# A change to a kernel

A Trainium2 kernel in raw Bass. Each change is traced through the code before it is run; then its result is given, and at the end why.

## The inputs

From the reference program:

~~~python
kernel_name = 'mk_macaron_d1_jaxref_r4_7a5e9a'
_drawn_inputs = setup_inputs
def setup_inputs(seed: int=0):
    np.random.seed(seed)
    _w = jnp.asarray
    def _L0_attn_setup():
        import jax, jax.numpy as jnp
        import numpy as np
        DIM = 256
        NUM_HEADS = 16
        DIM_HEAD = DIM // NUM_HEADS
        def _softmax(logits, axis=-1):
            logits = logits - jnp.max(logits, axis=axis, keepdims=True)
            e = jnp.exp(logits)
            return e / jnp.sum(e, axis=axis, keepdims=True)
        key = jax.random.key(seed)
        kx, kq, kk, kv, ko = jax.random.split(key, 5)
        s = 1.0 / np.sqrt(DIM)
        return {'x': jax.random.normal(kx, (4, 512, DIM), dtype=jnp.float32), 'Wq': jax.random.uniform(kq, (DIM, DIM), jnp.float32, -s, s), 'Wk': jax.random.uniform(kk, (DIM, DIM), jnp.float32, -s, s), 'Wv': jax.random.uniform(kv, (DIM, DIM), jnp.float32, -s, s), 'Wo': jax.random.uniform(ko, (DIM, DIM), jnp.float32, -s, s)}
    _L0_attn_in = _L0_attn_setup()
    def _L0_ffn_setup():
        import jax, jax.numpy as jnp
        import numpy as np
        BLOCK = 16
        _GRID = jnp.array([0.0, 0.5, 1.0, 1.5, 2.0, 3.0, 4.0, 6.0], dtype=jnp.float32)
        _MID = jnp.array([0.25, 0.75, 1.25, 1.75, 2.5, 3.5, 5.0], dtype=jnp.float32)
        def fp4_quant_dequant(x):
            shape = x.shape
            xb = x.reshape(shape[:-1] + (shape[-1] // BLOCK, BLOCK))
            scale = jnp.max(jnp.abs(xb), axis=-1, keepdims=True) / 6.0
            scale = jnp.maximum(scale, jnp.float32(1e-12))
            xn = xb / scale
            idx = jnp.searchsorted(_MID, jnp.abs(xn))
            q = _GRID[idx] * jnp.sign(xn) * scale
            return q.reshape(shape)
        def fp4_linear(x, w):
            xq = fp4_quant_dequant(x)
            wq = fp4_quant_dequant(w)
            return jnp.einsum('bsk,nk->bsn', xq, wq)
        key = jax.random.key(seed)
        k1, k2, k3, k4 = jax.random.split(key, 4)
        H, I = (256, 704)
        x = jax.random.normal(k1, (4, 1024, H), dtype=jnp.float32)
        w_gate = jax.random.normal(k2, (I, H), dtype=jnp.float32) * 0.02
        w_up = jax.random.normal(k3, (I, H), dtype=jnp.float32) * 0.02
        w_down = jax.random.normal(k4, (H, I), dtype=jnp.float32) * 0.02
        return {'x': x, 'w_gate': w_gate, 'w_up': w_up, 'w_down': w_down}
    _L0_ffn_in = _L0_ffn_setup()
    _d = {'L0_attn_x': _L0_attn_in['x'], 'L0_attn_Wq': _L0_attn_in['Wq'], 'L0_attn_Wk': _L0_attn_in['Wk'], 'L0_attn_Wv': _L0_attn_in['Wv'], 'L0_attn_Wo': _L0_attn_in['Wo'], 'L0_ffn_w_gate': _L0_ffn_in['w_gate'], 'L0_ffn_w_up': _L0_ffn_in['w_up'], 'L0_ffn_w_down': _L0_ffn_in['w_down']}
    _x0 = _d['L0_attn_x']
    _d['L0_attn_x'] = jax.random.normal(jax.random.fold_in(jax.random.key(seed), 1), (8, 1024, 256), dtype=_x0.dtype)
    del _x0
    return _d
def setup_inputs(seed=0):
    import zlib
    import numpy as np
    out = dict(_drawn_inputs(seed))
    spreads = {}
    factors = {'L0_attn_Wq': 5.036, 'L0_attn_Wk': 4.892}
    for name, (base, spread) in spreads.items():
        noise = np.random.default_rng([zlib.crc32(name.encode()), seed]).standard_normal(out[name].shape)
        drawn = base * np.exp(spread * noise) if base else spread * noise
        out[name] = jnp.asarray(drawn.astype(out[name].dtype))
    for name, factor in factors.items():
        out[name] = (out[name] * factor).astype(out[name].dtype)
    return out
~~~

## The kernel

This version passes the check below. Parts that the changes do not touch are left out, as marked.

~~~python
import numpy as np
import concourse.bass as bass
from concourse import mybir
from contextlib import ExitStack
F32 = mybir.dt.float32
BF16 = mybir.dt.bfloat16
F32R = mybir.dt.float32r
U32 = mybir.dt.uint32
ALU = mybir.AluOpType
ACT = mybir.ActivationFunctionType
AX = mybir.AxisListType
P = 128
BATCH, SEQ, DIM = 8, 1024, 256
HIDDEN = 704
HEADS, DH = 16, 16
ROWS = BATCH * SEQ
TILES = ROWS // P
SEQ_TILES = SEQ // P
KD = DIM // P
KH = -(-HIDDEN // P)
LAST_H = HIDDEN - (KH - 1) * P
BLK = 16
NB_D, NB_H = DIM // BLK, HIDDEN // BLK
EPS = 1e-5
CHUNK = 512
HALF_H = HIDDEN // 2
EXPONENT_BITS = 0x7F800000
HALF_MANTISSA = 0x00400000
MAGIC_SCALE = float(2 ** 22)
MAGIC_FLOOR = 1.5 * MAGIC_SCALE
TIE_DOWN = 1.0 + 2.0 ** -22
SCALE_MIN = 1e-12
GROUP = 4
GROUPS = HEADS // GROUP
STACK = 6 * DH
STACK_MAX = STACK + 2
VCOLS = DH + 1
VPAD = 32
RING = 4
MASKED = -1.0e30
def flat(ap):
    return ap.rearrange("p o c -> p (o c)")
def blocks(ap):
    return ap.rearrange("p (b i) -> p b i", i=BLK)
def spread(ap, n=BLK):
    return ap.unsqueeze(2).broadcast_to([ap.shape[0], ap.shape[1], n])
def passes(a, b):
    return (a[0], b[0]), (a[0], b[1]), (a[1], b[0])
def build(nc, x_in, wq_in, wk_in, wv_in, wo_in, wg_in, wu_in, wd_in, y_out):
    V, S, G, T = nc.vector, nc.scalar, nc.gpsimd, nc.tensor
    top = ExitStack()
    with top:
        def sem(name):
            return top.enter_context(nc.semaphore(name))
        def sb(ctx, name, shape, dt):
            return ctx.enter_context(nc.sbuf_tensor(name, shape, dt))
        bank = [top.enter_context(nc.psum_tensor(f"bank{i}", [P, CHUNK], F32)) for i in range(4)]
        wide = [top.enter_context(nc.psum_tensor(f"wide{i}", [P, 2, CHUNK], F32)) for i in range(2)]
        xs = sb(top, "xs", [P, TILES, DIM], F32)
        def split_weight(ctx, name, shape):
            return [sb(ctx, f"{name}_{part}", shape, F32R) for part in ("hi", "lo")]
        wguT = split_weight(top, "wguT", [P, KD, 2 * HIDDEN])
        wdT = split_weight(top, "wdT", [P, KH, DIM])
        woT = split_weight(top, "woT", [P, KD, DIM])
        ident = sb(top, "ident", [P, P], F32)
        neg_ident = sb(top, "neg_ident", [P, P], F32R)
        ident_bf = sb(top, "ident_bf", [P, P], BF16)
        mask_qk = sb(top, "mask_qk", [P, GROUP, P], BF16)
        mask_kq = sb(top, "mask_kq", [P, P], BF16)
        relu_bias = sb(top, "relu_bias", [P, 1], F32)
        minus_half = sb(top, "minus_half", [P, 4], F32)
        eps_tile = sb(top, "eps_tile", [P, 4], F32)
        def group_buffers(ctx, r):
            return (sb(ctx, f"q_stack{r}", [P, GROUP, SEQ], BF16), sb(ctx, f"k_stack{r}", [P, GROUP, SEQ], BF16),
                    sb(ctx, f"v_group{r}", [P, SEQ_TILES, GROUP, VCOLS], F32))
        ring = [group_buffers(top, 0)]
        until_qkv = top.enter_context(ExitStack())
        wqkvT = split_weight(until_qkv, "wqkvT", [P, 3, KD, DIM])
        qk_parts = [nc.dram_tensor(f"{n}_parts", [3, DIM, ROWS], BF16, kind="Internal").ap() for n in "qk"]
        v_ones = nc.dram_tensor("v_ones", [TILES, P, HEADS, VCOLS], F32, kind="Internal").ap()
        max_rows = nc.dram_tensor("max_rows", [BATCH * GROUPS, 2, GROUP * SEQ], BF16, kind="Internal").ap()
        attn_rows = nc.dram_tensor("attn_rows", [ROWS, DIM], F32, kind="Internal").ap()
# ... lines 83 to 85 left out
        with ExitStack() as ctx:
# ... lines 87 to 89 left out
            WN = KH * DIM
# ... lines 91 to 118 left out
            W_BANKS = 4
            fours = [turns[i:i + 4] for i in range(0, len(turns), 4)]
            def place(q, slot, cols, rows):
                return bank[q % W_BANKS][0:cols, slot * P:slot * P + rows]
            with nc.Block() as block:
# ... lines 124 to 137 left out
                        sp.dma_start(xs[:, t, :], x_view[:, t, :]).then_inc(x_loaded[b], 16)
                @block.gpsimd
                def _(pool):
                    G.memset(ident[:], 0.0).then_inc(consts, 1)
                    G.memset(mask_qk[:], 0.0).then_inc(consts, 1)
                    G.memset(mask_kq[:], 0.0).then_inc(consts, 1)
                    G.memset(relu_bias[:], -MAGIC_FLOOR).then_inc(consts, 1)
                    G.memset(minus_half[:], -0.5).then_inc(consts, 1)
                    G.memset(eps_tile[:], EPS).then_inc(consts, 1)
                    pool.wait_ge(consts, 6)
                    G.affine_select(out=ident[:], in_=ident[:], compare_op=ALU.not_equal, fill=1.0, base=0,
                                    pattern=[[-1, P]], channel_multiplier=1).then_inc(consts, 1)
                    G.affine_select(out=mask_qk[:], in_=mask_qk[:], compare_op=ALU.is_ge, fill=MASKED, base=0,
                                    pattern=[[0, GROUP], [-1, P]], channel_multiplier=1).then_inc(consts, 1)
                    G.affine_select(out=mask_kq[:], in_=mask_kq[:], compare_op=ALU.is_ge, fill=MASKED, base=0,
                                    pattern=[[1, P]], channel_multiplier=-1).then_inc(consts, 1)
                    pool.wait_ge(consts, 7)
                    G.tensor_copy(ident_bf[:], ident[:]).then_inc(consts, 1)
                    def over_scale(w):
                        n = sizes[w]
                        pool.wait_ge(w_rec, w + 1)
                        G.tensor_tensor(blocks(vv[:, w, :n]), blocks(flat_raw[w]), spread(rec[:, w, :n // BLK]),
                                        ALU.mult).then_inc(w_over, 1)
                    def times_scale(w):
                        n = sizes[w]
                        pool.wait_ge(w_fp4, w + 1)
                        G.tensor_tensor(blocks(flat_raw[w]), blocks(vv[:, w, :n]), spread(neg_scale[:, w, :n // BLK]),
                                        ALU.mult).then_inc(w_ready, 1)
# ... lines 166 to 172 left out
                def _(dve):
                    V.memset(raw[0][:, KH - 1, :], 0.0)
                    V.memset(raw[1][:, KH - 1, :], 0.0).then_inc(zeroed, 1)
                    dve.wait_ge(consts, 7)
                    V.tensor_scalar(neg_ident[:], ident[:], -1.0, None, ALU.mult).then_inc(negated, 1)
                    steps = 0
                    def scale(w):
                        nonlocal steps
                        nb = sizes[w] // BLK
                        dve.wait_ge(w_loaded[w], 32 if w < 2 else 16)
                        V.tensor_reduce(amax[:, w, :nb], blocks(flat_raw[w]), AX.X, ALU.max,
                                        apply_absolute_value=True).then_inc(w_step, 1)
                        dve.wait_ge(w_step, steps + 1)
                        V.tensor_scalar(dscale[:, w, :nb], amax[:, w, :nb], TIE_DOWN / 6.0, SCALE_MIN * TIE_DOWN,
                                        ALU.mult, ALU.max).then_inc(w_step, 1)
                        V.tensor_scalar(neg_scale[:, w, :nb], amax[:, w, :nb], -1.0 / 6.0, -SCALE_MIN, ALU.mult,
                                        ALU.min).then_inc(w_step, 1)
# ... lines 190 to 192 left out
                    def fp4(w):
# ... lines 194 to 198 left out
                        dve.wait_ge(w_step, steps + 1)
                        V.tensor_scalar(m, m, 1.5, MAGIC_SCALE, ALU.max, ALU.mult).then_inc(w_step, 1)
                        dve.wait_ge(w_step, steps + 2)
                        V.tensor_tensor(u, m, v, ALU.add).then_inc(w_step, 1)
                        dve.wait_ge(w_step, steps + 3)
                        V.tensor_tensor(v, m, u, ALU.subtract).then_inc(w_fp4, 1)
# ... lines 205 to 213 left out
                def _(pe):
                    pe.wait_ge(consts, 10)
                    def transposes(q):
                        w = fours[q][0][0]
                        if w < 3:
                            pe.wait_ge(w_ready, w + 1)
                        else:
                            pe.wait_ge(w_loaded[3], 64)
                        if q >= W_BANKS:
                            pe.wait_ge(w_lo, q - W_BANKS + 1)
                        for slot, (_, src, _, cols, rows) in enumerate(fours[q]):
                            last = T.matmul(place(q, slot, cols, rows), src, ident[0:rows, 0:rows], is_transpose=True,
                                            start=slot == 0, stop=True, skip_group_check=True)
                        last.then_inc(w_tp, 1)
                    def less_high(q):
                        pe.wait_ge(w_hi, q + 1)
                        for slot, (_, _, dst, cols, rows) in enumerate(fours[q]):
                            last = T.matmul(place(q, slot, cols, rows), neg_ident[0:cols, 0:cols], dst[0], start=False,
                                            stop=True, skip_group_check=True)
                        last.then_inc(w_rest, 1)
# ... lines 234 to 240 left out
                def _(act):
                    def copy(q, part, ready, copied):
                        act.wait_ge(ready, q + 1)
                        for slot, (_, _, dst, cols, rows) in enumerate(fours[q]):
                            last = S.copy(dst[part], place(q, slot, cols, rows))
                        last.then_inc(copied, 1)
                    for q in range(len(fours)):
                        copy(q, 0, w_tp, w_hi)
                        if q:
                            copy(q - 1, 1, w_rest, w_lo)
                    copy(len(fours) - 1, 1, w_rest, w_lo)
# ... lines 252 to 255 left out
        def feed_forward(phase, store):
            base = phase * TILES
            s = ffn_sem
            AHEAD = 4
            with ExitStack() as ctx:
                def tmp(name, shape, dt=F32):
                    return sb(ctx, f"ffn{phase}_{name}", shape, dt)
# ... lines 263 to 276 left out
                HT_PIECES = [(0, P, slice(0, 4 * P), slice(0, 4 * P)),
                             (1, P, slice(0, P), slice(4 * P, 5 * P)),
                             (1, LAST_H, slice(P, 2 * P), slice(5 * P, 6 * P))]
                def x_tile(i):
                    return flat(xs[:, bass.ds(i, 1), :])
                def halves(ap):
                    return ap.rearrange("p (a b) -> p a b", a=2)
                def ok(i):
                    return not isinstance(i, int) or 0 <= i < TILES
                def done(eng, name, i):
                    if isinstance(i, int) and base + i < 0:
                        return
                    eng.wait_ge(s[name], i + (base + 1))
                def steps(eng, step, before=None, between=None):
                    first, last, unroll = AHEAD, TILES - AHEAD, 4
# ... lines 292 to 302 left out
                with nc.Block() as block:
                    @block.vector
                    def _(dve):
                        def step(i, par):
# ... lines 307 to 325 left out
                            if ok(i):
                                done(dve, "h", i)
                                V.tensor_reduce(amax_h[:], blocks(h[:]), AX.X, ALU.max,
                                                apply_absolute_value=True).then_inc(s["amax_h"], 1)
                            if ok(i - 4):
                                done(dve, "down", i - 4)
                                V.scalar_tensor_tensor(out=x_tile(i - 4), in0=down_ps[:, 0:DIM], scalar=0.5,
                                                       in1=x_tile(i - 4), op0=ALU.mult,
                                                       op1=ALU.add).then_inc(s["resid"], 1)
                            if ok(i):
                                done(dve, "amax_h", i)
                                V.tensor_scalar(dscale_h[:], amax_h[:], TIE_DOWN / 6.0, SCALE_MIN * TIE_DOWN,
                                                ALU.mult, ALU.max).then_inc(s["dscale_h"], 1)
                            if ok(i + 3):
                                done(dve, "rstd", i + 3)
# ... lines 341 to 350 left out
                            if ok(i + 3):
                                done(dve, "z", i + 3)
                                V.tensor_reduce(amax_z[:], blocks(z[:]), AX.X, ALU.max,
                                                apply_absolute_value=True).then_inc(s["amax_z"], 1)
                            if ok(i + 4):
                                V.bn_aggr(aggr[:], stats[:]).then_inc(s["aggr"], 1)
                            if ok(i + 3):
                                done(dve, "amax_z", i + 3)
                                V.tensor_scalar(dscale_z[:], amax_z[:], TIE_DOWN / 6.0, SCALE_MIN * TIE_DOWN,
                                                ALU.mult, ALU.max).then_inc(s["dscale_z"], 1)
                                done(dve, "xq", i + 1)
                                V.tensor_scalar(nscale_z[:, 1 - par, :], amax_z[:], -1.0 / 6.0, -SCALE_MIN,
# ... lines 363 to 365 left out
                            if ok(i - 1):
                                done(dve, "magic_h", i - 1)
                                V.scalar_tensor_tensor(out=u_h[:], in0=magic_h[:], scalar=MAGIC_FLOOR,
                                                       in1=v_h[:, 1 - par, :], op0=ALU.add,
                                                       op1=ALU.add).then_inc(s["u_h"], 1)
                            if ok(i + 2):
                                done(dve, "xT_hi", i + 2)
                                V.tensor_tensor(xT[1][:, par, :], xT_ps[:, 0:DIM], xT[0][:, par, :].bitcast(F32),
                                                ALU.subtract).then_inc(s["xT_lo"], 1)
                            if ok(i - 1):
                                done(dve, "hq", i - 2)
                                done(dve, "u_h", i - 1)
                                V.scalar_tensor_tensor(out=g_h[:], in0=magic_h[:], scalar=MAGIC_FLOOR, in1=u_h[:],
                                                       op0=ALU.add, op1=ALU.subtract).then_inc(s["g_h"], 1)
                            if ok(i + 3):
                                done(dve, "v_z", i + 3)
# ... lines 382 to 385 left out
                        def first_batch():
                            dve.wait_ge(x_loaded[0], 16)
                        def other_batches():
                            for b in range(1, BATCH):
                                dve.wait_ge(x_loaded[b], 16)
# ... lines 391 to 396 left out
                    def _(pool):
                        def step(i, par):
# ... lines 399 to 404 left out
                            if ok(i + 2):
                                done(pool, "v_z", i + 2)
                                done(pool, "magic_z", i + 2)
                                G.tensor_tensor(u_z[:], magic_z[:], v_z[:], ALU.add).then_inc(s["u_z"], 1)
                                done(pool, "u_z", i + 2)
                                G.tensor_tensor(g_z[:], magic_z[:], u_z[:], ALU.subtract).then_inc(s["g_z"], 1)
# ... lines 411 to 419 left out
                            if ok(i + 4):
                                done(pool, "aggr", i + 4)
                                G.tensor_tensor(eps_var[:], aggr[:, 1:2], eps_tile[:, 0:1],
                                                ALU.add).then_inc(s["eps"], 1)
                                done(pool, "z", i + 3)
                                done(pool, "eps", i + 4)
# ... lines 426 to 433 left out
                    def _(act):
                        def step(i, par):
                            if ok(i - 1):
                                done(act, "g_h", i - 2)
                                done(act, "exp_h", i - 1)
                                S.activation(magic_h[:], exp_h[:], ACT.Relu, bias=relu_bias[:],
                                             scale=MAGIC_SCALE).then_inc(s["magic_h"], 1)
                            if ok(i + 1):
                                done(act, "h", i)
# ... lines 443 to 462 left out
                    def _(pe):
                        def up_project(ps, w0, xbuf, name):
                            for a in range(2):
                                for k in range(KD):
                                    for n, (x, w) in enumerate(passes(xT, wguT)):
                                        last = T.matmul(ps[:, a, 0:HALF_H], x[:, xbuf, k * P:(k + 1) * P],
                                                        w[:, k, w0 + a * HALF_H:w0 + (a + 1) * HALF_H],
                                                        start=k == 0 and n == 0, stop=k == KD - 1 and n == 2)
                            last.then_inc(s[name], 1)
# ... lines 472 to 513 left out
                    if store:
                        @block.sync
                        def _(sp):
                            with sp.Fori(0, TILES // 2) as it:
                                sp.wait_ge(s["resid"], it * 2 + (base + 2))
                                sp.dma_start(y_view[:, bass.ds(it * 2, 2), :],
                                             xs[:, bass.ds(it * 2, 2), :]).then_inc(s["stored"], 16)
                            sp.wait_ge(s["stored"], 16 * (TILES // 2))
# ... lines 522 to 527 left out
        LOADS = 6 + 6 + 1
        def fill(sp, b, g):
            r = g % RING
            qs, ks, vs = ring[r]
# ... lines 532 to 547 left out
        def project_qkv():
            s = qkv_sem
            CT = CHUNK // P
            CHUNKS = ROWS // CHUNK
            with ExitStack() as ctx:
# ... lines 553 to 564 left out
                def done(eng, name, c):
                    if isinstance(c, int) and c < 0:
                        return
                    eng.wait_ge(s[name], c + 1)
                def part_done(eng, name, c, j, per):
                    if isinstance(c, int) and c < 0:
                        return
                    eng.wait_ge(s[name], c * per + (j + 1))
                def has(c):
                    return not isinstance(c, int) or 0 <= c < CHUNKS
                def chunks(eng, step, before_last=None):
                    for c in range(-2, 2):
                        step(c, c % 2, c // 2)
                    with eng.Fori(0, (CHUNKS - 4) // 2) as it:
                        for par in range(2):
                            step(it * 2 + (2 + par), par, it + 1)
                    if before_last:
                        before_last()
                    for c in range(CHUNKS - 2, CHUNKS):
                        step(c, c % 2, c // 2)
                def tile(c, t):
                    return flat(xs[:, bass.ds(c * CT + t, 1), :])
                with nc.Block() as block:
# ... lines 588 to 590 left out
                            def rests(js):
                                for j in js:
                                    part_done(dve, "lo", c - 2, j, 4)
                                    part_done(dve, "hi", c, j, 4)
                                    V.tensor_tensor(rest[:, par, j, :], qk_ps[j][:, :], parts[:, par, j, 0, :],
                                                    ALU.subtract).then_inc(s["rest"], 1)
# ... lines 597 to 628 left out
                    def _(pool):
                        def step(c, par, turn):
                            if has(c + 2):
                                done(pool, "aggr", c + 2)
                                G.tensor_tensor(eps_var[:], aggr[:, :, 1:2].rearrange("p t o -> p (t o)"),
                                                eps_tile[:, :], ALU.add).then_inc(s["eps"], 1)
                                done(pool, "z", c + 1)
                                done(pool, "eps", c + 2)
# ... lines 637 to 647 left out
                            def project_qk(js):
                                for j in js:
                                    part_done(pe, "rest", c - 1, j, 4)
                                    for k in range(KD):
                                        for n, (w, x) in enumerate(passes(wqkvT, zT)):
                                            last = T.matmul(qk_ps[j][:, :],
                                                            w[:, j // 2, k, (j % 2) * P:(j % 2 + 1) * P],
                                                            x[:, par, k, :], start=k == 0 and n == 0,
                                                            stop=k == KD - 1 and n == 2)
                                    last.then_inc(s["qk"], 1)
# ... lines 658 to 685 left out
                            def highs(js):
                                for j in js:
                                    part_done(act, "qk", c, j, 4)
                                    S.copy(parts[:, par, j, 0, :], qk_ps[j][:, :]).then_inc(s["hi"], 1)
# ... lines 690 to 728 left out
                        def fill_first():
                            assert SEQ // CHUNK <= CHUNKS - 4
                            for par in range(2):
                                sp.wait_ge(v_out[par], 16 * (CHUNKS // 2 - 2))
                                sp.wait_ge(parts_out[par], 64 * (CHUNKS // 2 - 2))
                            fill(sp, 0, 0)
# ... lines 735 to 738 left out
        def attention():
            s = att_sem
            NG = BATCH * GROUPS
            STEPS = [(0, t) for t in range(4)] + [(1, t) for t in range(8)]
            NS = len(STEPS)
            widths = [CHUNK - max(0, t - 4 * j) * P for j, t in STEPS]
            UNITS = []
# ... lines 746 to 750 left out
            NU = len(UNITS)
            MAX_STEP = 7
# ... lines 753 to 758 left out
            EARLY = sum(len(units_of[i]) for i in range(MAX_STEP, NS))
            SLOTS = {0: (0, 0, 0, 0, 0), 1: (0, 1, 0, 0, 0), 2: (1, 0, 0, 1, 0), 3: (1, 0, 1, 0, 1), 4: (1, 1, 0, 1, 1),
                     5: (1, 1, 1, 1, 1)}
            TURN_OUT = {1: 1, 5: 0}
            BANKS = 3
            ENTRIES, plan = [], {}
            def enter(what):
                ENTRIES.append(what)
                return len(ENTRIES) - 1
# ... lines 768 to 777 left out
            NE = len(ENTRIES)
            assert NE == NU + 3 and NE % BANKS == 0
            bank_of = {what: e % BANKS for e, what in enumerate(ENTRIES)}
            FIRST = ([("unit", 0, u) for u in range(NU)] + [("unit", 1, u) for u in range(2)] + [("turn_max", 0)]
                     + [("unit", 1, u) for u in range(2, EARLY)])
            first_bank_of = {what: e % BANKS for e, what in enumerate(FIRST)}
            with ExitStack() as ctx:
                for r in range(1, RING):
                    ring.append(group_buffers(ctx, r))
                probs = sb(ctx, "probs", [P, 2, 2, 2, CHUNK], F32)
                part_max = sb(ctx, "part_max", [P, GROUP, SEQ_TILES, 2], F32)
                row_max = sb(ctx, "row_max", [P, GROUP * SEQ_TILES], F32)
                mT = sb(ctx, "mT", [GROUP * SEQ_TILES, 2, P], BF16)
                o_sb = sb(ctx, "o_sb", [P, CHUNK], F32)
                rl = sb(ctx, "rl", [P, 4, GROUP], F32)
                ao = sb(ctx, "ao", [P, 2, 4, GROUP * DH], F32)
                scores = wide
                o_ps, turn_ps = bank[0], bank[1:1 + BANKS]
                max_bank = turn_ps[bank_of["turn_max",]]
                pairs = (("scoresA", "probsA"), ("scoresB", "probsB"))
                def once(eng, name, n, k):
                    value = n + k
                    if isinstance(value, int) and value <= 0:
                        return
                    eng.wait_ge(s[name], value)
                def groups(eng, group):
                    for g in range(GROUPS):
                        group(0, g, False)
                    with eng.Fori(1, BATCH - 1) as b:
                        for g in range(GROUPS):
                            group(b, g, False)
                    for g in range(GROUPS):
                        group(BATCH - 1, g, True)
                LAST = (BATCH - 1, GROUPS - 1)
                def later(b, g, ahead, last):
                    if last and g + ahead >= GROUPS:
                        return None
                    return b + (g + ahead) // GROUPS, (g + ahead) % GROUPS
                def before(b, g):
                    if g:
                        return b, g - 1
                    return None if isinstance(b, int) and b == 0 else (b - 1, GROUPS - 1)
                with nc.Block() as block:
                    @block.sync
                    def _(sp):
                        def send_max(b, g):
                            r = g % RING
                            n = b * GROUPS + g
                            once(sp, "m_lo", n, 1)
                            once(sp, "m_hi", n, 1)
                            slot = max_rows[bass.ds(n, 1), :, :].rearrange("o a c -> (o a) c")
                            sp.dma_start(slot.rearrange("a (u q) -> u a q", q=P), mT[:, :, :]
                                         ).then_inc(s["m_stored"], 16)
                            sp.wait_ge(s["m_stored"], n * 16 + 16)
                            sp.dma_start(ring[r][0][STACK:STACK_MAX, :, :].rearrange("p h t -> p (h t)"), slot
                                         ).then_inc(max_loaded[r], 16)
                        def send_out(b, g, j):
                            n2 = (b * GROUPS + g) * 2 + j
                            once(sp, "ao", n2, 1)
                            rows = attn_rows[bass.ds(b * SEQ + j * CHUNK, CHUNK), g * GROUP * DH:(g + 1) * GROUP * DH]
                            sp.dma_start(rows.rearrange("(t p) c -> p t c", p=P), ao[:, j, :, :]
                                         ).then_inc(ao_stored[j], 16)
# ... lines 840 to 842 left out
                        def group(b, g, last):
                            n = b * GROUPS + g
                            prev, nxt = before(b, g), later(b, g, 3, last)
                            if nxt:
                                once(sp, "pv", n * NS, 0)
                                fill(sp, *nxt)
                            if prev:
                                send_out(*prev, 1)
                            send_out(b, g, 0)
                            nxt = later(b, g, 1, last)
                            if nxt:
                                send_max(*nxt)
# ... lines 855 to 858 left out
                    def loaded(eng, b, g):
                        eng.wait_ge(stack_loaded[g % RING], b * (16 * LOADS) + 16 * LOADS)
                    @block.tensor
                    def _(pe):
                        def bank_free(b, g, e):
                            e -= BANKS
                            while True:
# ... lines 866 to 878 left out
                                if kind == "turn_max" and later(b, g, 1, last):
                                    once(pe, "m_lo", n + 1, 1)
                                    return
                                if kind == "turn_out" and (which[0] == 0 or before(b, g)):
                                    once(pe, "ao", n * 2, 1 if which[0] == 0 else 0)
                                    return
                                e -= BANKS
                        def max_unit(b, g, u, ps):
                            qs, ks, _ = ring[g % RING]
                            h0, per, t, c, w = UNITS[u]
                            out = ps[:, 0:per * w].rearrange("p (h w) -> p h w", h=per)
                            for e in range(per):
                                mm = T.matmul(out[:, e, :], qs[0:STACK, h0 + e, t * P:(t + 1) * P],
                                              ks[0:STACK, h0 + e, c * CHUNK:c * CHUNK + w],
                                              start=e == 0, stop=True, skip_group_check=True)
                            if c == t // 4:
                                mm = T.matmul(out[:, :, w - P:w], ident_bf[:], mask_qk[:, 0:per, :], start=False,
                                              stop=True, skip_group_check=True)
                            mm.then_inc(s["smax"], 1)
                        def turn_max(b, g, ps):
                            once(pe, "mx", b * GROUPS + g, 1)
                            T.transpose(ps[0:GROUP * SEQ_TILES, 0:P], row_max[:], ident[:]).then_inc(s["mT"], 1)
                        def score_head(b, g, i, pair, e):
                            qs, ks, _ = ring[g % RING]
                            n = b * GROUPS + g
                            j, t = STEPS[i]
                            h = 2 * pair + e
                            if e == 0:
                                once(pe, pairs[pair][1], n * NS, i)
                            mm = T.matmul(scores[pair][:, e, 0:widths[i]], ks[0:STACK_MAX, h, t * P:(t + 1) * P],
                                          qs[0:STACK_MAX, h, (j + 1) * CHUNK - widths[i]:(j + 1) * CHUNK],
                                          start=True, stop=True)
                            if t >= 4 * j:
                                mm = T.matmul(scores[pair][:, e, 0:P], ident_bf[:], mask_kq[:], start=False, stop=True,
                                              skip_group_check=True)
                            if e == 1:
                                mm.then_inc(s[pairs[pair][0]], 1)
                        def values(b, g, i):
                            vs = ring[g % RING][2]
# ... lines 918 to 924 left out
                            for h in range(GROUP):
                                mm = T.matmul(o_ps[h * VPAD:h * VPAD + VCOLS, CHUNK - w:CHUNK], vs[:, t, h, :],
                                              probs[:, h // 2, i % 2, h % 2, 0:w],
                                              start=t == 0, stop=t == 4 * j + 3)
                            mm.then_inc(s["pv"], 1)
                        def turn_out(b, g, j, ps):
                            once(pe, "o_sb", (b * GROUPS + g) * 2, j + 1)
                            for t in range(4):
                                mm = T.transpose(ps[:, t * P:(t + 1) * P], o_sb[:, t * P:(t + 1) * P], ident[:])
                            mm.then_inc(s["oT"], 1)
                        loaded(pe, 0, 0)
                        for e, (kind, g, *which) in enumerate(FIRST):
# ... lines 937 to 979 left out
                    def _(act):
                        act.wait_ge(s["cleared"], 2)
                        def m_hi(b, g, ps):
                            n = b * GROUPS + g
                            once(act, "mT", n, 1)
                            if not (isinstance(n, int) and n == 0):
                                act.wait_ge(s["m_stored"], n * 16)
                            S.copy(mT[:, 0, :], ps[0:GROUP * SEQ_TILES, 0:P]).then_inc(s["m_hi"], 1)
                        def copy_out(b, g, j):
                            n = b * GROUPS + g
                            once(act, "pv", n * NS, (4, 12)[j])
                            once(act, "oT", n * 2, j)
                            S.copy(o_sb[:], o_ps[:, :]).then_inc(s["o_sb"], 1)
                        m_hi(0, 0, turn_ps[first_bank_of["turn_max", 0]])
                        def group(b, g, last):
                            n = b * GROUPS + g
                            prev, nxt = before(b, g), later(b, g, 1, last)
                            for i, w in enumerate(widths):
                                for pair, (sc, pr) in enumerate(pairs):
                                    once(act, sc, n * NS, i + 1)
                                    once(act, "pv", n * NS, i - 1)
                                    S.activation(probs[:, pair, i % 2, :, 0:w], scores[pair][:, :, 0:w], ACT.Exp,
                                                 scale=DH ** -0.5).then_inc(s[pr], 1)
                                if i == 0 and prev:
                                    copy_out(*prev, 1)
# ... lines 1005 to 1011 left out
                    def _(pool):
                        for r in range(RING):
                            G.memset(ring[r][1][STACK:STACK_MAX, :, :], -1.0).then_inc(s["filled"], 1)
                    @block.vector
                    def _(dve):
                        V.memset(part_max[:], MASKED).then_inc(s["cleared"], 1)
                        V.memset(o_ps[:, :], 0.0).then_inc(s["cleared"], 1)
                        dve.wait_ge(s["cleared"], 2)
                        def reduce_unit(b, g, u, ps):
                            n = b * GROUPS + g
                            h0, per, t, c, w = UNITS[u]
                            if u == 0:
                                once(dve, "mx", n, 0)
                            once(dve, "smax", n * NU, u + 1)
                            V.tensor_reduce(part_max[:, h0:h0 + per, t, c],
                                            ps[:, 0:per * w].rearrange("p (h w) -> p h w", h=per),
                                            AX.X, ALU.max).then_inc(s["reduced"], 1)
                        def finish_max(b, g):
                            n = b * GROUPS + g
                            once(dve, "reduced", n * NU, NU)
                            once(dve, "mT", n, 0)
                            V.tensor_reduce(row_max[:], part_max[:, :, :, :].rearrange("p h t c -> p (h t) c"),
                                            AX.X, ALU.max).then_inc(s["mx"], 1)
                        def m_lo(b, g, ps):
                            n = b * GROUPS + g
                            once(dve, "m_hi", n, 1)
                            V.tensor_tensor(mT[:, 1, :], ps[0:GROUP * SEQ_TILES, 0:P], mT[:, 0, :],
                                            ALU.subtract).then_inc(s["m_lo"], 1)
                        def sums(j):
                            return turn_ps[bank_of["turn_out", j]][:, :].rearrange("p (t h c) -> p t h c", t=4, h=GROUP)
                        def one_over(b, g, j):
                            n = b * GROUPS + g
                            once(dve, "ao", n * 2, j)
                            once(dve, "oT", n * 2, j + 1)
                            V.reciprocal(rl[:, :, :], sums(j)[:, :, :, DH:DH + 1].rearrange("p t h o -> p t (h o)")
                                         ).then_inc(s["rl"], 1)
                        def divide(b, g, j):
                            n = b * GROUPS + g
                            once(dve, "rl", n * 2, j + 1)
                            if not (isinstance(n, int) and n == 0):
                                dve.wait_ge(ao_stored[j], n * 16)
                            V.tensor_tensor(ao[:, j, :, :].rearrange("p t (h d) -> p t h d", h=GROUP),
                                            sums(j)[:, :, :, 0:DH],
                                            rl[:, :, :].unsqueeze(3).broadcast_to([P, 4, GROUP, DH]),
                                            ALU.mult).then_inc(s["ao"], 1)
                        for e, (kind, g, *which) in enumerate(FIRST):
                            if kind == "unit":
                                reduce_unit(0, g, *which, turn_ps[e % BANKS])
                            if (kind, g, *which) == ("unit", 0, NU - 1):
                                finish_max(0, 0)
                            if (kind, g, *which) == ("unit", 1, 3):
                                m_lo(0, 0, turn_ps[first_bank_of["turn_max", 0]])
                        def group(b, g, last):
                            prev, nxt = before(b, g), later(b, g, 1, last)
                            for i in range(NS):
                                units = [(later(b, g, ahead, last), u, turn_ps[bank_of["unit", ahead, u]])
                                         for ahead, u in units_of[i] if later(b, g, ahead, last)]
                                halves = {2: (prev, 1), 6: ((b, g), 0)}.get(i)
                                if i == MAX_STEP and nxt:
                                    finish_max(*nxt)
                                if i == MAX_STEP + 1 and nxt:
                                    m_lo(*nxt, max_bank)
                                if halves and halves[0]:
                                    one_over(*halves[0], halves[1])
                                for of, u, ps in units[:1]:
                                    reduce_unit(*of, u, ps)
                                if halves and halves[0]:
                                    divide(*halves[0], halves[1])
                                for of, u, ps in units[1:]:
                                    reduce_unit(*of, u, ps)
                        groups(dve, group)
                        one_over(*LAST, 1)
                        divide(*LAST, 1)
        out_sem = {n: sem(f"out_{n}") for n in "aT aT_hi aT_lo proj resid".split()}
        A_RING = 4
        a_loaded = [sem(f"a_loaded{i}") for i in range(A_RING)]
        def project_out():
            s = out_sem
            CT = CHUNK // P
            CHUNKS = ROWS // CHUNK
            with ExitStack() as ctx:
# ... lines 1093 to 1096 left out
                def done(eng, name, c):
                    if isinstance(c, int) and c < 0:
                        return
                    eng.wait_ge(s[name], c + 1)
                def has(c):
                    return not isinstance(c, int) or 0 <= c < CHUNKS
                def chunks(eng, step):
                    for c in range(-1, A_RING):
                        step(c, c % A_RING, c // A_RING)
                    with eng.Fori(1, CHUNKS // A_RING - 1) as turn:
                        for n in range(A_RING):
                            step(turn * A_RING + n, n, turn)
                    for c in range(CHUNKS - A_RING, CHUNKS):
                        step(c, c % A_RING, c // A_RING)
                with nc.Block() as block:
                    @block.sync
                    def _(sp):
                        def step(c, r, turn):
                            if has(c):
                                done(sp, "aT", c - A_RING)
                                sp.dma_start(a[:, r, :, :], attn_rows[bass.ds(c * CHUNK, CHUNK), :]
                                             .rearrange("(t p) c -> p t c", p=P)).then_inc(a_loaded[r], 16)
                        chunks(sp, step)
# ... lines 1120 to 1143 left out
                    def _(act):
                        def step(c, r, turn):
                            if has(c + 1):
                                buf = (r + 1) % 2
                                done(act, "proj", c - 1)
                                done(act, "aT", c + 1)
                                for k in range(KD):
                                    last = S.copy(aT[0][:, buf, k, :], aT_ps[buf][:, k, :])
                                last.then_inc(s["aT_hi"], 1)
                        chunks(act, step)
# ... lines 1154 to 1176 left out
_INS = ["L0_attn_x", "L0_attn_Wq", "L0_attn_Wk", "L0_attn_Wv", "L0_attn_Wo", "L0_ffn_w_gate", "L0_ffn_w_up",
        "L0_ffn_w_down"]
def kernel(**inputs):
# ... lines 1180 to 1185 left out
    for name in _INS:
        a = _np.ascontiguousarray(inputs[name])
        arrays[f"in_{name}"] = a
        args.append(nc.dram_tensor(f"in_{name}", a.shape, _mybir.dt.from_np(a.dtype), kind="ExternalInput").ap())
    shape = arrays["in_L0_attn_x"].shape
    args.append(nc.dram_tensor("out_y", shape, _mybir.dt.float32, kind="ExternalOutput").ap())
# ... lines 1192 to 1195 left out
~~~

## The check

Each version is built for the chip and then run in the instruction-level simulator with its race detector on. The run must end, and the outputs must be finite and agree with the reference within bounds. A version can fail by a data race, a semaphore race, a deadlock, NaN or inf, wrong values, a read of memory that it has not written, or a refusal by the build. The simulator fills memory that was never written with NaN and refuses most reads of bytes that still belong to an earlier tile.

## Change 1, to the kernel above

~~~diff
--- before.py
+++ after.py
@@ -65,7 +65,7 @@
         ident = sb(top, "ident", [P, P], F32)
         neg_ident = sb(top, "neg_ident", [P, P], F32R)
         ident_bf = sb(top, "ident_bf", [P, P], BF16)
-        mask_qk = sb(top, "mask_qk", [P, GROUP, P], BF16)
+        mask_qk = sb(top, "mask_qk", [P, CHUNK], F32)
         mask_kq = sb(top, "mask_kq", [P, P], BF16)
         relu_bias = sb(top, "relu_bias", [P, 1], F32)
         minus_half = sb(top, "minus_half", [P, 4], F32)
@@ -147,8 +147,8 @@
                     pool.wait_ge(consts, 6)
                     G.affine_select(out=ident[:], in_=ident[:], compare_op=ALU.not_equal, fill=1.0, base=0,
                                     pattern=[[-1, P]], channel_multiplier=1).then_inc(consts, 1)
-                    G.affine_select(out=mask_qk[:], in_=mask_qk[:], compare_op=ALU.is_ge, fill=MASKED, base=0,
-                                    pattern=[[0, GROUP], [-1, P]], channel_multiplier=1).then_inc(consts, 1)
+                    G.affine_select(out=mask_qk[:], in_=mask_qk[:], compare_op=ALU.is_ge, fill=MASKED, base=CHUNK - P,
+                                    pattern=[[-1, CHUNK]], channel_multiplier=1).then_inc(consts, 1)
                     G.affine_select(out=mask_kq[:], in_=mask_kq[:], compare_op=ALU.is_ge, fill=MASKED, base=0,
                                     pattern=[[1, P]], channel_multiplier=-1).then_inc(consts, 1)
                     pool.wait_ge(consts, 7)
@@ -890,10 +890,7 @@
                             for e in range(per):
                                 mm = T.matmul(out[:, e, :], qs[0:STACK, h0 + e, t * P:(t + 1) * P],
                                               ks[0:STACK, h0 + e, c * CHUNK:c * CHUNK + w],
-                                              start=e == 0, stop=True, skip_group_check=True)
-                            if c == t // 4:
-                                mm = T.matmul(out[:, :, w - P:w], ident_bf[:], mask_qk[:, 0:per, :], start=False,
-                                              stop=True, skip_group_check=True)
+                                              start=True, stop=True)
                             mm.then_inc(s["smax"], 1)
                         def turn_max(b, g, ps):
                             once(pe, "mx", b * GROUPS + g, 1)
@@ -1023,9 +1020,18 @@
                             if u == 0:
                                 once(dve, "mx", n, 0)
                             once(dve, "smax", n * NU, u + 1)
-                            V.tensor_reduce(part_max[:, h0:h0 + per, t, c],
-                                            ps[:, 0:per * w].rearrange("p (h w) -> p h w", h=per),
-                                            AX.X, ALU.max).then_inc(s["reduced"], 1)
+                            if c == t // 4:
+                                dve.nop(nofuse=True)
+                                for e in range(per):
+                                    last = V.tensor_tensor_reduce(
+                                        out=ps[:, e * w:(e + 1) * w], in0=ps[:, e * w:(e + 1) * w], in1=mask_qk[:, CHUNK - w:CHUNK],
+                                        scale=1.0, scalar=MASKED, op0=ALU.add, op1=ALU.max,
+                                        accum_out=part_max[:, h0 + e, t, c:c + 1])
+                            else:
+                                last = V.tensor_reduce(part_max[:, h0:h0 + per, t, c],
+                                                       ps[:, 0:per * w].rearrange("p (h w) -> p h w", h=per),
+                                                       AX.X, ALU.max)
+                            last.then_inc(s["reduced"], 1)
                         def finish_max(b, g):
                             n = b * GROUPS + g
                             once(dve, "reduced", n * NU, NU)
@@ -1069,15 +1075,17 @@
                                 halves = {2: (prev, 1), 6: ((b, g), 0)}.get(i)
                                 if i == MAX_STEP and nxt:
                                     finish_max(*nxt)
-                                if i == MAX_STEP + 1 and nxt:
-                                    m_lo(*nxt, max_bank)
                                 if halves and halves[0]:
                                     one_over(*halves[0], halves[1])
                                 for of, u, ps in units[:1]:
                                     reduce_unit(*of, u, ps)
                                 if halves and halves[0]:
                                     divide(*halves[0], halves[1])
-                                for of, u, ps in units[1:]:
+                                for of, u, ps in units[1:-1]:
+                                    reduce_unit(*of, u, ps)
+                                if i == MAX_STEP and nxt:
+                                    m_lo(*nxt, max_bank)
+                                for of, u, ps in units[1:][-1:]:
                                     reduce_unit(*of, u, ps)
                         groups(dve, group)
                         one_over(*LAST, 1)
~~~

### Trace

**Step 1. Inventory.**
- Hunk 1: `mask_qk` changes from [P, 4, 128] BF16 (1024 bytes per partition) to [P, 512] F32 (2048 bytes).
- Hunk 2: its `affine_select` gets `base=CHUNK - P` = 384 and `pattern=[[-1, CHUNK]]`. The `consts` increment stays.
- Hunk 3: in `max_unit`, every score matmul is `start=True`, and the mask matmul is gone. `smax` rides on the last score matmul.
- Hunk 4: in `reduce_unit`, diagonal units use a nop and `per` calls of `tensor_tensor_reduce`, in place on the `turn_ps` bank, with the accumulator going into `part_max`. Other units keep `tensor_reduce`. There is one `reduced` increment per unit.
- Hunk 5: in the vector `group`, `m_lo` moves from the start of step 8 to step 7, ahead of the last unit. `units[1:]` is split.

**Step 2. Bytes and first write of the mask.** Growth is 1 KiB per partition, so no total is formed. `G.memset(mask_qk[:], 0.0)` covers all 512 columns, and `pool.wait_ge(consts, 6)` stands before the select. Increments are still six memsets, three selects and one copy, which is the 10 that `pe.wait_ge(consts, 10)` needs. Does the new reader, the vector engine, see the finished mask? The select belongs to the setup block and the read to a later block. In addition the PE passes `consts` ≥ 10 before any weight transpose, and the work that follows rests on those transposes. The old PE reader in `attention` is replaced by a reader on the other side of the same block boundaries.

**Step 3. Mask geometry.** The select keeps 0 where 384 + p − c ≥ 0 and writes −1e30 elsewhere. The slice is `mask_qk[:, CHUNK - w:CHUNK]`, so local key k is c = 512 − w + k, and it is kept when k ≤ p + w − 128.
- w = 128: k ≤ p, the triangle over the whole piece.
- w = 256: k ≤ p + 128, so the first 128 keys are free and the triangle lies on the last 128.
- w = 512: k ≤ p + 384, the same picture.

The removed matmul placed its triangle at `w - P:w` with the same direction, so the result agrees. Every row keeps at least one key (p = 0, w = 128 keeps k = 0), so no row maximum is the fill.

**Step 4. Repeated `start=True` in one bank.** With per = 4 and w = 128, four matmuls write columns 0–127, 128–255, 256–383 and 384–511. The Trainium skill's PSUM page says that `first_mm` clears bits over the bank and not data. Could a cleared bit lose a sum? Nothing accumulates any more: the `start=False` matmul is removed and each output is a single pass. The earlier slices keep their data. Matmuls complete in order by the TensorE page, so `mm.then_inc(s["smax"], 1)` on the last covers all of them.

**Step 5. Operands of the new instruction.** in0 is PSUM F32 and in1 is SBUF F32, so only one tensor input is from PSUM. Output is PSUM F32, a 4-byte write. `accum_out` is `part_max[:, h0 + e, t, c:c + 1]`, [P, 1] F32 in SBUF. Shapes of in0, in1 and out are all [128, w]. The instruction computes score + mask, then a maximum seeded at −1e30. A score added to −1e30 in fp32 stays finite. The output overwrites exactly its input at the same addresses, so no shifted overlap arises.

**Step 6. Neighbours and waits of the new reduces.** The wait `once(dve, "smax", n * NU, u + 1)` stands before the nop, so the queue cannot pass it. For per = 4, calls e = 0..3 touch disjoint bank columns and disjoint `part_max` elements; no call reads another's result. Only the last carries `reduced`. Does that cover the first three accumulator writes? The skill's PSUM page gives the VectorE queue as strict FIFO, and the VectorE page's DRAIN rule concerns a dependent reader without a semaphore. Here the reader, `finish_max`, waits `once(dve, "reduced", n * NU, NU)`. The count stays one per unit, so NU per group still matches. The PE's reuse of the bank goes through `bank_free`, whose unit branch is left out; it now guards a writer as well as a reader, and the increment follows both.

**Step 7. `part_max` reuse.** The `u == 0` wait on `mx` stays ahead of both branches, so unit 0 of a later group cannot overwrite before the preceding `finish_max` has read. Unwritten future-key entries keep MASKED from the opening memset.

**Step 8. Does the split of `units` lose a unit?**
- Length 0: nothing.
- Length 1: `units[:1]` takes it; `units[1:-1]` and `units[1:][-1:]` are empty.
- Length 2: first, nothing, second.
- Length 4: 0, then 1 and 2, then 3.

Each runs once and in order.

**Step 9. `m_lo` earlier.** Its guard is `once(dve, "m_hi", n, 1)`, with the same values as before. Its bank is protected on the PE by `once(pe, "m_lo", n + 1, 1)`; an earlier read releases that sooner. `m_hi` waits on `m_stored` before writing `mT`, so the `mT[:, 1, :]` write is ordered after the old send.

**Step 10. Can the move close a cycle?** Only one order changes: the last unit of step 7 is now reduced after `m_lo` instead of before. A cycle needs `m_hi` to depend on that reduction. `finish_max` stays at the start of step 7, so `mx` is available. The PE then needs `turn_max` issued. With three banks, an entry waits for the one three positions back; `FIRST` shows the turn after units 0 and 1, with `m_lo` after unit 3, the last before the shared bank returns. If step 7 follows that shape, the turn waits only on entries older than the last unit. The ACT must also reach `m_hi`; its place and the PE plan are left out, so this cannot be closed fully. The opposite cycle, a unit in the turn's bank awaiting `m_lo`, is made less likely by the move.

**Step 11. Last trips.** At batch 7, g = 2, `later(…, 2, last)` is None and the units at step 7 are empty if they are two groups ahead, while `nxt` exists and `m_lo` still runs. At g = 3, `nxt` is None and neither `finish_max` nor `m_lo` runs, as intended. Counts match.

**Step 12. Weighing.** No printed line yields a fault. The mask geometry, PSUM bits, operand rules and semaphore counts all hold. The riskiest new access is the in-place PSUM write by the vector engine; the `smax` wait before it and the `reduced` increment on the last call close it. Remaining doubt lies with the moved `m_lo` wait against the unseen ACT and PE schedule, and with the builder's acceptance of the fused reduce. A pass is forecast.

Verdict before the run: it passes the check (chance of passing: 80 in 100).

### Result

The version passed the check.

## Why change 1 passed

A near version failed with a data race:

~~~text
RaceCondition: Single-core race (core 0)
WRITE(unused) without proper synchronization with prior op WRITE(unused) which is DVE instruction #1537, but this WRITE is only synchronized with DVE instructions through #1534.
Prior Instruction I-9070 : DVE TENSOR_TENSOR_REDUCE_ADD_MAX out=[dt.float32@unused_set+512:[[1024, 128], [1, 128]], dt.float32@part_max_set+16:[[64, 128], [1, 1]]] in=[dt.float32@bank1_set+128:[[512, 128], [1, 128]], dt.float32@mask_qk_set+384:[[512, 128], [1, 128]], -1000000000000000000000000000000, 1] isa_opcode=174 verify=True op_name=TENSOR_TENSOR_REDUCE_ADD_MAX rd1_en=True subdim=0 shape=CustomDveShape.TTSS imm2=0.0 row=1 perf_max=0 stateful=False 
[cut]
~~~

From that version to this one:

~~~diff
--- before.py
+++ after.py
@@ -791,5 +791,4 @@
                 o_sb = sb(ctx, "o_sb", [P, CHUNK], F32)
                 rl = sb(ctx, "rl", [P, 4, GROUP], F32)
-                unused = sb(ctx, "unused", [P, 2, CHUNK], F32)
                 ao = sb(ctx, "ao", [P, 2, 4, GROUP * DH], F32)
                 scores = wide
@@ -1026,5 +1025,5 @@
                                 for e in range(per):
                                     last = V.tensor_tensor_reduce(
-                                        out=unused[:, (u + e) % 2, 0:w], in0=ps[:, e * w:(e + 1) * w], in1=mask_qk[:, CHUNK - w:CHUNK],
+                                        out=ps[:, e * w:(e + 1) * w], in0=ps[:, e * w:(e + 1) * w], in1=mask_qk[:, CHUNK - w:CHUNK],
                                         scale=1.0, scalar=MASKED, op0=ALU.add, op1=ALU.max,
                                         accum_out=part_max[:, h0 + e, t, c:c + 1])
~~~

The easiest place to break is the discarded elementwise output of `tensor_tensor_reduce`. Up to four calls per diagonal unit issue back to back on the vector engine with no wait between them.

The line that keeps it right is `out=ps[:, e * w:(e + 1) * w]`. Each call writes over its own input slice, and the slices of one unit are disjoint. The unit's `once(dve, "smax", n * NU, u + 1)` orders these writes after the scores. `last.then_inc(s["reduced"], 1)` marks their end; how `bank_free` uses it for units is left out.

The near version wrote to `unused[:, (u + e) % 2, 0:w]`, only two slots. Its message names I-9070, which writes `unused_set+512` (slot 1) and `part_max_set+16` from `bank1_set+128`. At 16 `part_max` elements per head, that is head 1, t = 0, c = 0, so e = 1 when h0 = 0. The later write is cut from the message, and `UNITS` is left out. It may be a call of a later unit: e = 0 of the next unit would take slot 1 again. In a four-call unit, e = 2 would already have repeated slot 0 after e = 0, a pair that the printed message does not name.

The deciding rule comes from the message: a second DVE write to the same bytes needs synchronization with the first, and it was "only synchronized with DVE instructions through #1534". Queue order did not count.

The trace in hindsight. The forecast was right. Step 6 decided it: calls e = 0..3 touch disjoint bank columns and disjoint `part_max` elements, and `reduced` follows the last. Recounting agrees: `consts` makes 6 + 3 + 1 = 10, and the mask keeps k ≤ p + w − 128. Step 6's `bank_free` remark and step 10's PE and ACT order rested on left-out lines. Step 11's "two groups ahead" was stated conditionally, with the contents of `units_of` left out. The result settles, for the simulator and build, the doubts about the moved `m_lo` and about the builder accepting the fused reduce. Chip behaviour is not run.

To carry over. When a fused reduce must also write an elementwise result that nobody reads, check where successive calls put it. A small rotating scratch repeats a slot with no wait between the writes, while disjoint slices within the unit do not.
